# Rebalancing the end of the layer pipeline: residual sum of the last sequence moved to VectorE, and the slot step rescheduled for the closing iterations

A Trainium2 kernel in raw Bass, reviewed for correctness before it was run.

## The reference

~~~python
import numpy as np
import jax
import jax.numpy as jnp
def _softmax(x, axis=-1):
    return jax.nn.softmax(x, axis=axis)
def _gelu(x):
    return jax.nn.gelu(x, approximate=True)
def _silu(x):
    return jax.nn.silu(x)
def _sigmoid(x):
    return jax.nn.sigmoid(x)
def _layernorm(x, axis=-1, eps=1e-05):
    m = jnp.mean(x, axis=axis, keepdims=True)
    v = jnp.var(x, axis=axis, keepdims=True)
    return (x - m) / jnp.sqrt(v + eps)
def _scatter_add(tgt, idx, src, axis=0):
    return tgt.at[idx].add(src)
def _segment_sum(src, seg, n):
    return jax.ops.segment_sum(src, seg, n)
kernel_name = 'mk_seq_preln_d1_jaxref_r8_4e3b61'
def setup_inputs(seed: int=0):
    np.random.seed(seed)
    _w = jnp.asarray
    def _L0_attn_setup():
        import jax, jax.numpy as jnp
        import numpy as np
        T, N, D, H = (128, 32, 128, 128)
        LR = 0.001
        def _recon(params, z):
            W1, b1, W2, b2 = params
            h = jax.nn.gelu(z @ W1.T + b1, approximate=False)
            return z + h @ W2.T + b2
        key = jax.random.key(seed)
        ks = jax.random.split(key, 6)
        sd = 1.0 / np.sqrt(D)
        sh = 1.0 / np.sqrt(H)
        s4 = 1.0 / np.sqrt(H // 4)
        return {'in_seq': jax.random.normal(ks[0], (T, N, D), jnp.float32), 't_k': jax.random.normal(ks[1], (H, D), jnp.float32) * sd, 't_v': jax.random.normal(ks[2], (H, D), jnp.float32) * sd, 't_q': jax.random.normal(ks[3], (H, D), jnp.float32) * sd, 'W1': jax.random.normal(ks[4], (H // 4, H), jnp.float32) * sh, 'b1': jnp.zeros((H // 4,), jnp.float32), 'W2': jax.random.normal(ks[5], (H, H // 4), jnp.float32) * s4, 'b2': jnp.zeros((H,), jnp.float32)}
    _L0_attn_in = _L0_attn_setup()
    def _L0_ffn_setup():
        import math
        import jax
        import jax.numpy as jnp
        import numpy as np
        B, T, D = (1, 256, 128)
        H, KV, DH = (16, 4, 64)
        E, TOPK, DFF = (32, 4, 128)
        WINDOW = 128
        EPS = 1e-05
        ROPE_BASE = 150000.0
        ROPE_SCALE = 32.0
        def _rmsnorm(x, w):
            rms = jax.lax.rsqrt(jnp.mean(x * x, axis=-1, keepdims=True) + EPS)
            return w * (x * rms)
        def _apply_rope(x, sin, cos):
            x1, x2 = (x[..., ::2], x[..., 1::2])
            out = jnp.stack([x1 * cos - x2 * sin, x1 * sin + x2 * cos], axis=-1)
            return out.reshape(x.shape)
        key = jax.random.key(seed)
        ks = jax.random.split(key, 12)
        s = 0.02
        return {'x': jax.random.normal(ks[0], (B, T, D), jnp.float32), 'attn_norm_w': 1.0 + 0.02 * jax.random.normal(ks[1], (D,), jnp.float32), 'ffn_norm_w': 1.0 + 0.02 * jax.random.normal(ks[2], (D,), jnp.float32), 'qkv_w': s * jax.random.normal(ks[3], (D, H * DH + 2 * KV * DH), jnp.float32), 'qkv_b': s * jax.random.normal(ks[4], (H * DH + 2 * KV * DH,), jnp.float32), 'proj_w': s * jax.random.normal(ks[5], (H * DH, D), jnp.float32), 'proj_b': s * jax.random.normal(ks[6], (D,), jnp.float32), 'attn_sink': 0.5 * jax.random.normal(ks[7], (H,), jnp.float32), 'gate_w': s * jax.random.normal(ks[8], (D, E), jnp.float32), 'gate_b': s * jax.random.normal(ks[9], (E,), jnp.float32), 'W_up': s * jax.random.normal(ks[10], (E, D, 2 * DFF), jnp.float32), 'W_down': s * jax.random.normal(ks[11], (E, DFF, D), jnp.float32)}
    _L0_ffn_in = _L0_ffn_setup()
    _d = {'L0_attn_in_seq': _L0_attn_in['in_seq'], 'L0_attn_t_k': _L0_attn_in['t_k'], 'L0_attn_t_v': _L0_attn_in['t_v'], 'L0_attn_t_q': _L0_attn_in['t_q'], 'L0_attn_W1': _L0_attn_in['W1'], 'L0_attn_b1': _L0_attn_in['b1'], 'L0_attn_W2': _L0_attn_in['W2'], 'L0_attn_b2': _L0_attn_in['b2'], 'L0_ffn_attn_norm_w': _L0_ffn_in['attn_norm_w'], 'L0_ffn_ffn_norm_w': _L0_ffn_in['ffn_norm_w'], 'L0_ffn_qkv_w': _L0_ffn_in['qkv_w'], 'L0_ffn_qkv_b': _L0_ffn_in['qkv_b'], 'L0_ffn_proj_w': _L0_ffn_in['proj_w'], 'L0_ffn_proj_b': _L0_ffn_in['proj_b'], 'L0_ffn_attn_sink': _L0_ffn_in['attn_sink'], 'L0_ffn_gate_w': _L0_ffn_in['gate_w'], 'L0_ffn_gate_b': _L0_ffn_in['gate_b'], 'L0_ffn_W_up': _L0_ffn_in['W_up'], 'L0_ffn_W_down': _L0_ffn_in['W_down']}
    _x0 = _d['L0_attn_in_seq']
    _d['L0_attn_in_seq'] = jax.random.normal(jax.random.fold_in(jax.random.key(seed), 1), (16, 256, 128), dtype=_x0.dtype)
    del _x0
    return _d
def reference(L0_attn_in_seq, L0_attn_t_k, L0_attn_t_v, L0_attn_t_q, L0_attn_W1, L0_attn_b1, L0_attn_W2, L0_attn_b2, L0_ffn_attn_norm_w, L0_ffn_ffn_norm_w, L0_ffn_qkv_w, L0_ffn_qkv_b, L0_ffn_proj_w, L0_ffn_proj_b, L0_ffn_attn_sink, L0_ffn_gate_w, L0_ffn_gate_b, L0_ffn_W_up, L0_ffn_W_down):
    def _L0_attn_ref(in_seq, t_k, t_v, t_q, W1, b1, W2, b2):
        import jax, jax.numpy as jnp
        import numpy as np
        T, N, D, H = (128, 32, 128, 128)
        LR = 0.001
        def _recon(params, z):
            W1, b1, W2, b2 = params
            h = jax.nn.gelu(z @ W1.T + b1, approximate=False)
            return z + h @ W2.T + b2
        def loss_fn(params, z, y):
            return jnp.mean((_recon(params, z) - y) ** 2)
        def step(params, x):
            z = x @ t_k.T
            y = x @ t_v.T
            grads = jax.grad(loss_fn)(params, z, y)
            new_params = jax.tree_util.tree_map(lambda p, g: jax.lax.stop_gradient(p - LR * g), params, grads)
            out = _recon(new_params, x @ t_q.T)
            return (new_params, out)
        _, outs = jax.lax.scan(step, (W1, b1, W2, b2), in_seq)
        return outs
    def _L0_ffn_ref(x, attn_norm_w, ffn_norm_w, qkv_w, qkv_b, proj_w, proj_b, attn_sink, gate_w, gate_b, W_up, W_down):
        import math
        import jax
        import jax.numpy as jnp
        import numpy as np
        B, T, D = (1, 256, 128)
        H, KV, DH = (16, 4, 64)
        E, TOPK, DFF = (32, 4, 128)
        WINDOW = 128
        EPS = 1e-05
        ROPE_BASE = 150000.0
        ROPE_SCALE = 32.0
        def _rmsnorm(x, w):
            rms = jax.lax.rsqrt(jnp.mean(x * x, axis=-1, keepdims=True) + EPS)
            return w * (x * rms)
        def _apply_rope(x, sin, cos):
            x1, x2 = (x[..., ::2], x[..., 1::2])
            out = jnp.stack([x1 * cos - x2 * sin, x1 * sin + x2 * cos], axis=-1)
            return out.reshape(x.shape)
        Bx, Tx, Dx = x.shape
        h = _rmsnorm(x, attn_norm_w)
        qkv = h @ qkv_w + qkv_b
        q = qkv[..., :H * DH].reshape(Bx, Tx, H, DH).transpose(0, 2, 1, 3)
        k = qkv[..., H * DH:H * DH + KV * DH].reshape(Bx, Tx, KV, DH).transpose(0, 2, 1, 3)
        v = qkv[..., H * DH + KV * DH:].reshape(Bx, Tx, KV, DH).transpose(0, 2, 1, 3)
        pos = jnp.arange(Tx, dtype=jnp.float32) / ROPE_SCALE
        inv_freq = 1.0 / ROPE_BASE ** (jnp.arange(0, DH, 2, dtype=jnp.float32) / DH)
        freqs = pos[:, None] * inv_freq[None, :]
        sin, cos = (jnp.sin(freqs), jnp.cos(freqs))
        q = _apply_rope(q, sin, cos)
        k = _apply_rope(k, sin, cos)
        rep = H // KV
        k = jnp.repeat(k, rep, axis=1)
        v = jnp.repeat(v, rep, axis=1)
        logits = jnp.einsum('bhqd,bhkd->bhqk', q, k) / math.sqrt(DH)
        i = jnp.arange(Tx)[:, None]
        j = jnp.arange(Tx)[None, :]
        mask = (j > i) | (i - j > WINDOW)
        logits = jnp.where(mask, -jnp.inf, logits)
        lse = jax.nn.logsumexp(logits, axis=-1, keepdims=True)
        denom_log = jnp.logaddexp(lse, attn_sink.reshape(1, H, 1, 1))
        attn = jnp.exp(logits - denom_log)
        y = jnp.einsum('bhqk,bhkd->bhqd', attn, v)
        y = y.transpose(0, 2, 1, 3).reshape(Bx, Tx, H * DH)
        x = x + (y @ proj_w + proj_b)
        h2 = _rmsnorm(x, ffn_norm_w).reshape(Bx * Tx, Dx)
        glogits = h2 @ gate_w + gate_b
        topv, topi = jax.lax.top_k(glogits, TOPK)
        gw = jax.nn.softmax(topv, axis=-1)
        N = Bx * Tx
        combine = jnp.zeros((N, E), x.dtype).at[jnp.arange(N)[:, None], topi].add(gw)
        def body(acc, we):
            wu, wd, ce = we
            ug = h2 @ wu
            u, g = (ug[:, :DFF], ug[:, DFF:])
            return (acc + ce[:, None] * (jax.nn.silu(g) * u @ wd), None)
        y2, _ = jax.lax.scan(body, jnp.zeros_like(h2), (W_up, W_down, combine.T))
        return x + y2.reshape(Bx, Tx, Dx)
    x = L0_attn_in_seq
    x = x + _L0_attn_ref(_layernorm(x, axis=-1), L0_attn_t_k, L0_attn_t_v, L0_attn_t_q, L0_attn_W1, L0_attn_b1, L0_attn_W2, L0_attn_b2)
    x = x + _L0_ffn_ref(_layernorm(x, axis=-1), L0_ffn_attn_norm_w, L0_ffn_ffn_norm_w, L0_ffn_qkv_w, L0_ffn_qkv_b, L0_ffn_proj_w, L0_ffn_proj_b, L0_ffn_attn_sink, L0_ffn_gate_w, L0_ffn_gate_b, L0_ffn_W_up, L0_ffn_W_down)
    return x
_drawn_inputs = setup_inputs
def setup_inputs(seed=0):
    import zlib
    import numpy as np
    out = dict(_drawn_inputs(seed))
    spreads = {'L0_attn_b1': (0.0, 0.1), 'L0_attn_b2': (0.0, 0.1)}
    factors = {'L0_attn_t_k': 8.0,
     'L0_attn_t_v': 8.0,
     'L0_ffn_attn_norm_w': 8.0,
     'L0_ffn_ffn_norm_w': 8.0,
     'L0_ffn_qkv_w': 4.43,
     'L0_ffn_qkv_b': 8.0,
     'L0_ffn_proj_w': 4.651,
     'L0_ffn_proj_b': 6.765,
     'L0_ffn_attn_sink': 8.0,
     'L0_ffn_gate_w': 8.0,
     'L0_ffn_gate_b': 8.0,
     'L0_ffn_W_up': 8.0,
     'L0_ffn_W_down': 8.0}
    for name, (base, spread) in spreads.items():
        noise = np.random.default_rng([zlib.crc32(name.encode()), seed]).standard_normal(out[name].shape)
        drawn = base * np.exp(spread * noise) if base else spread * noise
        out[name] = jnp.asarray(drawn.astype(out[name].dtype))
    for name, factor in factors.items():
        out[name] = (out[name] * factor).astype(out[name].dtype)
    return out
~~~

## The kernel before

This version passed the check below.

Parts that the change does not touch are left out, as marked.

~~~python
from contextlib import ExitStack
import concourse.bass as bass
import concourse.mybir as mybir
F32 = mybir.dt.float32
BF16 = mybir.dt.bfloat16
I32 = mybir.dt.int32
U32 = mybir.dt.uint32
ALU = mybir.AluOpType
ACT = mybir.ActivationFunctionType
AX = mybir.AxisListType
P = 128
SEQS, TOK, D = 16, 256, 128
TPS = TOK // P
TILES = SEQS * TPS
HID = 32
LR = 0.001
GRAD_SCALE = -LR * 2.0 / (TOK * D)
HEADS, KV, DH = 16, 4, 64
PAIRS = HEADS // 2
HALF = DH // 2
QKV = (HEADS + 2 * KV) * DH
UNITS = 6
CHUNKS = 3 * TPS
EXPERTS, TOPK, DFF = 32, 4, 128
EPS = 1e-5
TINY = 1e-30
INV_SQRT_2PI = 0.3989422804014327
REGION = SEQS * TOK + P
MAX_TILES = 160
COLS = -(-MAX_TILES // P)
WIDE = D + 3 * TOPK
GROUP = 4
GROUPS = MAX_TILES // GROUP
TAIL = MAX_TILES - SEQS * TOK * TOPK // P
SPARE = MAX_TILES * P
CLEAR_ROWS = 4
CLEAR = P * CLEAR_ROWS
CLEARS = -(-REGION // CLEAR)
CLEAR_PARTS = 4
ROWS = EXPERTS * REGION + TAIL * P
# ... lines 41 to 56 left out
def send_pick(m, par, c):
    m["nc"].gpsimd.indirect_dma_start(
        m["xs"], bass.IndirectOffsetOnAxis(ap=m["slot"][:, par, c:c + 1], axis=0),
        m["h2"][:, par, c // TOPK, :], None).then_inc(m["sent"][par], 16)
def program(nc, a, out):
    with ExitStack() as ctx:
        def sb(name, shape, dt=F32):
            return ctx.enter_context(nc.sbuf_tensor(name, shape, dt))
# ... lines 65 to 90 left out
        m["xs"] = nc.dram_tensor("expert_rows", [ROWS, WIDE], F32, kind="Internal").ap()
        m["ys"] = nc.dram_tensor("expert_out", [SPARE + SEQS * TOK * TOPK, D], F32, kind="Internal").ap()
        m["h2"] = sb("h2", [P, 2, TPS, WIDE])
        m["slot"] = sb("slot", [P, 2, TPS * TOPK], U32)
        m["sent"] = [ctx.enter_context(nc.semaphore(f"sent_{k}")) for k in ("even", "odd")]
        m["before_f"] = sb("before_f", [P, P])
        m["bias_f"] = sb("bias_f", [NB_ROWS, NB // NB_ROWS])
        for n in ("cleared", "first_loaded", "fast_loaded", "x_loaded", "small_loaded", "attn_loaded", "moe_loaded", "tail_zeroed"):
            m[n] = ctx.enter_context(nc.semaphore(n))
        m["zeros"] = sb("zeros", [P, CLEAR_ROWS, WIDE])
        m["blank"] = [ctx.enter_context(nc.semaphore(f"blank{k}")) for k in range(CLEARS)]
# ... lines 102 to 104 left out
FIRST_LOADS, FAST_LOADS, X_LOADS, SMALL_LOADS, ATTN_LOADS, MOE_LOADS = 5, 5, 2, 9, 5, 2
NB = QKV + D + EXPERTS
NB_ROWS = 106
# ... lines 108 to 164 left out
def layers(m):
    nc, x, ident = m["nc"], m["x"], m["ident"]
    fast, fast2, b1 = m["fast"], m["fast2"], m["b1"]
    with ExitStack() as ctx:
        def sb(name, shape, dt=F32):
            return ctx.enter_context(nc.sbuf_tensor("l_" + name, shape, dt))
        def ps(name):
            return ctx.enter_context(nc.psum_tensor("l_" + name, [P, 512], F32))
# ... lines 173 to 201 left out
        yT = sb("yT", [P, 2, PAIRS, TOK])
        xx, x2, x2sq = (sb(n, [P, TPS, D]) for n in "xx x2 x2sq".split())
        ss, h2T = sb("ss", [P, TPS]), sb("h2T", [P, TOK])
        glog, top, idx = sb("glog", [P, TPS, EXPERTS]), sb("top", [P, TPS, 8]), sb("idx", [P, TPS, 8], U32)
# ... lines 206 to 214 left out
        names = (
# ... lines 216 to 218 left out
            "s_ps mx nm es_in es_out exped den rec normed t_ps probT y_ps yT "
            "proj_ps xx x2 ss rms2 h2 h2_ps h2T gate_ps glog top w_in wexp wrec idx idxf hot picked rank_ps "
            "place prod masksum slotf slot x_sum").split()
        s = {n: ctx.enter_context(nc.semaphore("l_" + n)) for n in names}
        block = ctx.enter_context(nc.Block())
        def live(k):
            return 0 <= k < SEQS
        def run(iteration, early=0, late=0):
            for n in range(-early, SEQS + 4 + late):
                iteration(n, n % 2)
        def chunk_bank(n, c):
            return score[2] if n == 2 and c % 2 == 1 else side_q
        def tile_of(q, t):
            return bass.ds(q * TPS + t, 1)
        def at_unit(n, par, u):
            A, p = n - 3, (par + 1) % 2
# ... lines 235 to 261 left out
        def _(pe):
# ... lines 263 to 316 left out
            def x_turn(n, par):
                F = n
# ... lines 319 to 327 left out
            def z_products(n, par):
                F, O = n, n - 1
# ... lines 330 to 339 left out
            def a_products(n, par):
                F, O = n, n - 1
# ... lines 342 to 350 left out
            def z_rows(n, par):
                F = n
# ... lines 353 to 360 left out
            def residual_cols(n, par):
                F = n
# ... lines 363 to 371 left out
            def residual_rows(n, par):
                F = n
# ... lines 374 to 382 left out
            def hidden_grad(n, par):
                F = n
# ... lines 385 to 392 left out
            def output(n, par):
                O = n - 1
# ... lines 395 to 404 left out
            def gradients(n, par):
                F, O = n, n - 1
# ... lines 407 to 419 left out
            def norm_turn(n, par):
                O = n - 1
# ... lines 422 to 431 left out
            def qkv(n, par, c):
                N = n - 2
# ... lines 434 to 449 left out
            def qk_turn(n, par, c):
                N = n - 2
# ... lines 452 to 459 left out
            def project(n, par, t, k):
                B = n - 4
# ... lines 462 to 473 left out
            def h2_turn(n, par):
                B = n - 4
# ... lines 476 to 481 left out
            def gate(n, par):
                B = n - 4
# ... lines 484 to 490 left out
            def ranks(n, par):
                B = n - 4
# ... lines 493 to 505 left out
            FOLDS = (8, 10, 11)
            def idle(n, par, u):
                if 0 <= n < 3:
                    keep_clock(1, turned[0])
                if n == 1 and u in FOLDS:
# ... lines 511 to 518 left out
                    if k == 2:
                        mm(turned[1][:, 0:EXPERTS], m["ones_bf"][:], m["bias3"][:, QKV + D:QKV + D + EXPERTS],
                           start=True, stop=True).then_inc(s["fold_ps"], 1)
                elif n == SEQS + 3:
                    keep_clock(1, score[2])
            def iteration(n, par):
# ... lines 525 to 596 left out
        def _(v):
            V = nc.vector
# ... lines 599 to 667 left out
            def a_bias(n, par):
                F, O = n, n - 1
# ... lines 670 to 675 left out
            def a_rows(n, par):
                F = n
# ... lines 678 to 686 left out
            def slope_pdf(n, par):
                F = n
# ... lines 689 to 700 left out
            def slope_cdf(n, par):
                F = n
# ... lines 703 to 712 left out
            def hidden_grad(n, par):
                F = n
# ... lines 715 to 719 left out
            def output(n, par):
                O = n - 1
                if not live(O):
                    return
                v.wait_ge(s["out_ps"], O + 1)
                xt = x[:, bass.ds(O * TPS, TPS), :]
                V.tensor_tensor(xt, tiles(side_f[:, 0:TOK]), xt, ALU.add).then_inc(s["x1"], 1)
                v.wait_ge(s["x1"], O + 1)
                for t in range(TPS):
# ... lines 729 to 732 left out
            def normed_rows(n, par):
                O = n - 1
# ... lines 735 to 740 left out
            def update(n, par):
                F = n
# ... lines 743 to 746 left out
                                       op0=ALU.mult, op1=ALU.add).then_inc(s["w"], 1)
                V.scalar_tensor_tensor(out=fast2[:], in0=side_f[:, P:2 * P], scalar=GRAD_SCALE,
                                       in1=fast2[:], op0=ALU.mult, op1=ALU.add).then_inc(s["w"], 1)
                V.scalar_tensor_tensor(out=b1[:], in0=side_f[:, 2 * P:2 * P + 1], scalar=GRAD_SCALE,
                                       in1=b1[:], op0=ALU.mult, op1=ALU.add).then_inc(s["w"], 1)
            def rope(n, par, c):
                N = n - 2
                if not live(N):
                    return
                t, heads = c % 2, (4 if c < 2 else 8)
                if n == 2 and c == 0:
                    v.wait_ge(m["attn_loaded"], ATTN_LOADS * 16)
                v.wait_ge(s["qkv_ps"], N * CHUNKS + c + 1)
                after(v, s["qk_ps"], N * CHUNKS + c - 1)
                src = chunk_bank(n, c)[:, 0:heads * DH].rearrange("p (h a f) -> p h a f", h=heads, a=2)
                cos = m["rope"][:, t, 0, :][:, None, None, :].broadcast_to([P, heads, 2, HALF])
                sin = m["rope"][:, t, 1, :][:, None, :].broadcast_to([P, heads, HALF])
                dc = t_cos[:, c % 2, 0:heads * DH].rearrange("p (h a f) -> p h a f", h=heads, a=2)
                dn = t_sin[:, c % 2, 0:heads * DH].rearrange("p (h a f) -> p h a f", h=heads, a=2)
                V.tensor_tensor(dc, src, cos, ALU.mult).then_inc(s["cos"], 1)
                V.scalar_tensor_tensor(out=dn[:, :, 0, :], in0=src[:, :, 1, :], scalar=-1.0, in1=sin,
                                       op0=ALU.mult, op1=ALU.mult).then_inc(s["sin"], 1)
                V.tensor_tensor(dn[:, :, 1, :], src[:, :, 0, :], sin, ALU.mult).then_inc(s["sin"], 1)
            def centred(n, par):
                B = n - 4
                if not live(B):
                    return
                for t in range(TPS):
                    V.tensor_scalar(xx[:, t, :], x[:, tile_of(B, t), :].squeeze(1), mean_all[:, tile_of(B, t)],
                                    rs_all[:, tile_of(B, t)], ALU.subtract, ALU.mult).then_inc(s["xx"], 1)
            def attended(n, par):
                B = n - 4
                if not live(B):
                    return
                v.wait_ge(s["xx"], TPS * B + TPS)
                after(v, s["x_sum"], B)
                v.wait_ge(s["proj_ps"], 4 * B + 4)
                V.tensor_tensor(x2[:], tiles(side_g[:, 0:TOK]), xx[:], ALU.add).then_inc(s["x2"], 1)
                v.wait_ge(s["x2"], B + 1)
                for t in range(TPS):
                    V.tensor_tensor_reduce(out=x2sq[:, t, :], in0=x2[:, t, :], in1=x2[:, t, :], scale=1.0,
                                           scalar=0.0, op0=ALU.mult, op1=ALU.add,
                                           accum_out=ss[:, t:t + 1]).then_inc(s["ss"], 1)
            def h2_rows(n, par):
                B = n - 4
                if not live(B):
                    return
                after(v, sent[par], (B - par) * (TPS * TOPK * 8))
                v.wait_ge(s["rms2"], 2 * B + 2)
                for t in range(TPS):
                    V.tensor_scalar(h2[:, par, t, 0:D], x2[:, t, :], ss[:, t:t + 1], None, ALU.mult).then_inc(s["h2"], 1)
                V.tensor_copy(h2[:, par, :, D + TOPK:D + 2 * TOPK], m["pick_row"][:, bass.ds(B * TPS, TPS), :])
            def pick(n, par):
                B = n - 4
                if not live(B):
                    return
                v.wait_ge(s["gate_ps"], B + 1)
                if B == 0:
                    v.wait_ge(s["folded"], 5)
                V.tensor_tensor(glog[:], side_g[:, 0:TPS * EXPERTS].rearrange("p (t e) -> p t e", t=TPS),
                                gate_b[:, None, :].broadcast_to([P, TPS, EXPERTS]), ALU.add).then_inc(s["glog"], 1)
                v.wait_ge(s["glog"], B + 1)
                for t in range(TPS):
                    V.max(top[:, t, :], glog[:, t, :]).then_inc(s["top"], 1)
                v.wait_ge(s["top"], TPS * B + TPS)
                V.tensor_scalar(ntop[:], top[:, :, 0], -1.0, None, ALU.mult).then_inc(s["w_in"], 1)
                for t in range(TPS):
                    V.max_index(idx[:, t, :], top[:, t, :], glog[:, t, :]).then_inc(s["idx"], 1)
            def one_hot(n, par):
                B = n - 4
                if not live(B):
                    return
                v.wait_ge(s["idx"], TPS * B + TPS)
                V.tensor_copy(idxf[:], idx[:]).then_inc(s["idxf"], 1)
                v.wait_ge(s["idxf"], B + 1)
                for t in range(TPS):
                    V.tensor_tensor(hot[:, t], m["iota_e"][:, None, :].broadcast_to([P, TOPK, EXPERTS]),
                                    idxf[:, t, 0:TOPK][:, :, None].broadcast_to([P, TOPK, EXPERTS]), ALU.is_equal) \
                        .then_inc(s["hot"], 1)
                v.wait_ge(s["hot"], TPS * B + TPS)
                with nc.allow_low_precision("sums of four 0/1 values, exact in bfloat16"):
                    for t in range(TPS):
                        V.tensor_reduce(picked[:, t, :], hot[:, t].rearrange("p k e -> p e k"), AX.X, ALU.add) \
                            .then_inc(s["picked"], 1)
            def places(n, par):
                B = n - 4
                if not live(B):
                    return
                v.wait_ge(s["rank_ps"], B + 1)
                V.tensor_tensor(place[:], side_g[:, 0:TPS * EXPERTS].rearrange("p (t e) -> p t e", t=TPS),
                                m["base_e"][:, None, :].broadcast_to([P, TPS, EXPERTS]), ALU.add) \
                    .then_inc(s["place"], 1)
                v.wait_ge(s["wexp"], TPS * B + TPS)
                V.reciprocal(wrec[:], wsum[:]).then_inc(s["wrec"], 1)
            def slots(n, par):
                B = n - 4
                if not live(B):
                    return
                v.wait_ge(s["prod"], B + 1)
                slotf = h2[:, par, :, D:D + TOPK]
                V.tensor_reduce(slotf, prod[:], AX.X, ALU.add).then_inc(s["slotf"], 1)
                v.wait_ge(s["wrec"], B + 1)
                V.tensor_tensor(h2[:, par, :, D + 2 * TOPK:WIDE], wexp[:],
                                wrec[:, :, None].broadcast_to([P, TPS, TOPK]), ALU.mult)
                v.wait_ge(s["slotf"], B + 1)
                V.tensor_copy(slot[:, par].rearrange("p (t k) -> p t k", t=TPS), slotf).then_inc(s["slot"], 1)
            def other_stats(n, k):
                if n != k // 5:
                    return
                if k == 0:
                    v.wait_ge(m["x_loaded"], X_LOADS * 16)
                input_stats(4 * k + 2, min(4 * k + 6, TILES))
            def folded_weights(k):
                cols = slice(k * 512, (k + 1) * 512)
                v.wait_ge(s["fold_ps"], k + 1)
                V.scalar_tensor_tensor(out=m["wqkv"][:, cols], in0=score[k][:], scalar=1.0 / P,
                                       in1=m["wqkv"][:, cols], op0=ALU.mult, op1=ALU.subtract).then_inc(s["folded"], 1)
            def prepared(n, u):
                if n == 1 and u == 0:
                    constants()
                    v.wait_ge(m["attn_loaded"], ATTN_LOADS * 16)
                    V.tensor_scalar(m["wqkv"][:], m["wqkv"][:], m["norms"][:, 0:1], -1.0, ALU.mult, ALU.mult) \
                        .then_inc(s["folded"], 1)
                if n == 1 and 1 <= u < 3:
                    folded_weights(u - 1)
                if n == 2 and u == 0:
                    folded_weights(2)
                    v.wait_ge(s["fold_ps"], 4)
                    V.tensor_copy(gate_b[:], turned[1][:, 0:EXPERTS]).then_inc(s["folded"], 1)
            def iteration(n, par):
                sinks(n, par, 0)
                x_norm(n, par)
                prepared(n, 0)
                recips(n - 1, 1 - par, 5)
                scaled(n - 1, 1 - par, 5, 0)
                rope(n, par, 0)
                scaled(n - 1, 1 - par, 5, 1)
                slots(n - 1, 1 - par)
                sums_out(n, par, 0)
                maxima(n, par, 1)
                recips(n, par, 0)
                shifts(n, par, 1)
                scaled(n, par, 0, 0)
                sinks(n, par, 1)
                scaled(n, par, 0, 1)
                rope(n, par, 1)
                a_bias(n, par)
                maxima(n, par, 2)
                shifts(n, par, 2)
                sums_out(n, par, 1)
                sinks(n, par, 2)
                recips(n, par, 1)
                centred(n, par)
                scaled(n, par, 1, 0)
                scaled(n, par, 1, 1)
                rope(n, par, 2)
                a_rows(n, par)
                other_stats(n, 0)
                attended(n, par)
                sums_out(n, par, 2)
                recips(n, par, 2)
                scaled(n, par, 2, 0)
                maxima(n, par, 3)
                shifts(n, par, 3)
                h2_rows(n, par)
                sinks(n, par, 3)
                slope_pdf(n, par)
                other_stats(n, 1)
                other_stats(n, 5)
                other_stats(n, 6)
                other_stats(n, 7)
                rope(n, par, 3)
                scaled(n, par, 2, 1)
                slope_cdf(n, par)
                other_stats(n, 2)
                maxima(n, par, 4)
                shifts(n, par, 4)
                sums_out(n, par, 3)
                hidden_grad(n, par)
                other_stats(n, 3)
                other_stats(n, 4)
                prepared(n, 1)
                sinks(n, par, 4)
                recips(n, par, 3)
                pick(n, par)
                scaled(n, par, 3, 0)
                scaled(n, par, 3, 1)
                rope(n, par, 4)
                maxima(n, par, 5)
                sums_out(n, par, 4)
                shifts(n, par, 5)
                sinks(n, par, 5)
                recips(n, par, 4)
                scaled(n, par, 4, 0)
                output(n, par)
                scaled(n, par, 4, 1)
                one_hot(n, par)
                rope(n, par, 5)
                maxima(n + 1, 1 - par, 0)
                shifts(n + 1, 1 - par, 0)
                if n == 0:
                    input_rows(1)
                update(n, par)
                prepared(n, 2)
                normed_rows(n, par)
                places(n, par)
                sums_out(n, par, 5)
            def input_stats(first, last):
                for t in range(first, last):
                    V.bn_stats(stats0[:, t, :], x[:, t, :]).then_inc(s["stat0"], 1)
                v.wait_ge(s["stat0"], first + last)
                for t in range(first, last):
                    V.bn_aggr(mv0[:, t, :], stats0[:, t, :]).then_inc(s["stat0"], 1)
            def constants():
                v.wait_ge(m["small_loaded"], SMALL_LOADS * 16)
                src = m["bias_f"]
                for k in range(3):
                    V.tensor_copy(part[:, k, :], src[:]).then_inc(s["part"], 1)
                    if k < 2:
                        v.wait_ge(s["part"], 2 * k + 1)
                        V.tensor_tensor(rest[:, k, :], src[:], part[:, k, :], ALU.subtract).then_inc(s["part"], 1)
                        v.wait_ge(s["part"], 2 * k + 2)
                        src = rest[:, k, :]
                V.tensor_copy(m["ident_bf"][:], ident[:])
                V.tensor_copy(m["mask2"][:], m["mask_f"][:, None, :].broadcast_to([P, 2, 2 * P]))
                V.tensor_copy(m["mask1"][:], m["mask_f"][:, None, P:].broadcast_to([P, 4, P]))
                V.tensor_copy(m["before"][:], m["before_f"][:])
                V.tensor_scalar(m["base_e"][:], m["iota_e"][:], float(REGION), None, ALU.mult)
                sinks = m["negsink"][:]
                V.tensor_scalar(sink_s[:], sinks.rearrange("p (j i h) -> p j h i", j=4, i=2), -1.0, None, ALU.mult)
                V.tensor_scalar(sink_f[:], sinks.rearrange("p (g i h) -> p g h i", g=2, i=4), -1.0, None, ALU.mult) \
                    .then_inc(s["constants"], 1)
                v.wait_ge(s["constants"], 1)
            V.memset(h[:], 0.0)
            V.memset(da[:], 0.0)
            V.memset(hT2[:], 0.0).then_inc(s["cleared"], 1)
            v.wait_ge(s["cleared"], 1)
            V.memset(hT2[HID:HID + 1, :, :], 1.0).then_inc(s["ready"], 1)
            v.wait_ge(m["first_loaded"], FIRST_LOADS * 16)
            v.wait_ge(m["fast_loaded"], FAST_LOADS * 16)
            V.tensor_tensor(dkvT[:], m["tkT"][:], m["tvT"][:], ALU.subtract).then_inc(s["ready"], 1)
            input_stats(0, TPS)
            input_rows(0)
            run(iteration, 1, 1)
        @block.scalar
        def _(act):
            A_ = nc.scalar
            def sink_terms(n, par, u):
                A, ap, u, done = at_unit(n, par, u)
                if not live(A):
                    return
                b, w = u % 2, len(unit(u)[0])
                act.wait_ge(s["es_in"], done)
                A_.activation(es[:, b, :, 0:w], es[:, b, :, 0:w], ACT.Exp).then_inc(s["es_out"], 1)
            def exps(n, par, u, h):
                A, ap, u, done = at_unit(n, par, u)
                if not live(A):
                    return
                b, w = u % 2, len(unit(u)[0])
# ... lines 1006 to 1034 left out
            def zT_out(n, par):
                F, O = n, n - 1
# ... lines 1037 to 1042 left out
            def gelus(n, par):
                F, O = n, n - 1
# ... lines 1045 to 1059 left out
            def hT_out(n, par):
                O = n - 1
# ... lines 1062 to 1066 left out
            def v_out(n, par, c):
                N = n - 2
# ... lines 1069 to 1073 left out
            def qk_out(n, par, c):
                N = n - 2
# ... lines 1076 to 1086 left out
            def h2T_out(n, par):
                B = n - 4
# ... lines 1089 to 1092 left out
            def weights(n, par):
                B = n - 4
# ... lines 1095 to 1139 left out
                take_probs(n, par, 3, 0)
                take_probs(n, par, 3, 1)
                qk_out(n, par, 4)
                exps(n, par, 5, 0)
                take_y(n, par, 3)
                weights(n, par)
                take_probs(n, par, 4, 0)
                sink_terms(n, par, 5)
                take_probs(n, par, 4, 1)
                exps(n, par, 5, 1)
                exps(n + 1, 1 - par, 0, 0)
                qk_out(n, par, 5)
                hT_out(n, par)
            run(iteration, 1, 1)
        @block.gpsimd
        def _(pool):
            g = nc.gpsimd
            def rope_add(n, par, c):
                N = n - 2
                if not live(N):
                    return
                w = (4 if c < 2 else 8) * DH
                pool.wait_ge(s["sin"], 2 * (N * CHUNKS + c) + 2)
                g.tensor_tensor(t_cos[:, c % 2, 0:w], t_cos[:, c % 2, 0:w], t_sin[:, c % 2, 0:w], ALU.add).then_inc(s["added"], 1)
            def norms(n, par):
                O = n - 1
                if not live(O):
                    return
                pool.wait_ge(s["stat"], 4 * O + 4)
                g.tensor_scalar(rs[:], mv[:, :, 1], EPS, None, ALU.add).then_inc(s["small"], 1)
                g.tensor_copy(mean_all[:, bass.ds(O * TPS, TPS)], mv[:, :, 0])
                pool.wait_ge(s["small"], O * 6 + 1)
                g.tensor_tensor(rs[:], rs[:], m["neghalf"][:, 0:TPS], ALU.pow).then_inc(s["small"], 1)
                pool.wait_ge(s["small"], O * 6 + 2)
                g.tensor_tensor(sq[:], rs[:], rs[:], ALU.mult).then_inc(s["small"], 1)
                g.tensor_copy(rs_all[:, bass.ds(O * TPS, TPS)], rs[:])
                pool.wait_ge(s["small"], O * 6 + 3)
                g.tensor_tensor(sq[:], sq[:], mv[:, :, 1], ALU.mult).then_inc(s["small"], 1)
                pool.wait_ge(s["small"], O * 6 + 4)
                g.tensor_scalar(sq[:], sq[:], EPS, None, ALU.add).then_inc(s["small"], 1)
                pool.wait_ge(s["small"], O * 6 + 5)
                g.tensor_tensor(sq[:], sq[:], m["neghalf"][:, 0:TPS], ALU.pow).then_inc(s["small"], 1)
                pool.wait_ge(s["small"], O * 6 + 6)
                g.tensor_tensor(rms[:], sq[:], rs[:], ALU.mult).then_inc(s["norms"], 1)
            def rms2(n, par):
                B = n - 4
                if not live(B):
                    return
                pool.wait_ge(s["ss"], B * 2 + 2)
                g.tensor_scalar(ss[:], ss[:], 1.0 / D, EPS, ALU.mult, ALU.add).then_inc(s["rms2"], 1)
                pool.wait_ge(s["rms2"], 2 * B + 1)
                g.tensor_tensor(ss[:], ss[:], m["neghalf"][:, 0:TPS], ALU.pow).then_inc(s["rms2"], 1)
                xt = x[:, bass.ds(B * TPS, TPS), :]
                g.tensor_tensor(xt, xt, x2[:], ALU.add).then_inc(s["x_sum"], 1)
            def spread(n, par):
                B = n - 4
                if not live(B):
                    return
                pool.wait_ge(s["place"], B + 1)
                g.tensor_tensor(prod[:], hot[:], place[:, :, None, :].broadcast_to([P, TPS, TOPK, EXPERTS]),
                                ALU.mult).then_inc(s["prod"], 1)
                for t in range(TPS):
                    after(pool, s["masksum"], TPS * B + t)
                    g.tensor_tensor(m["masksum"][:], m["masksum"][:], picked[:, t, :], ALU.add) \
                        .then_inc(s["masksum"], 1)
            def send(n, par, i):
                if n == SEQS + 3 and i > 1:
                    return
                dispatch(n, par, i)
            def last_sends(n, par):
                if n == SEQS + 3:
                    dispatch(n, par, 2)
                    dispatch(n, par, 3)
            def dispatch(n, par, i):
                B = n - 5
                if not live(B):
                    return
                if i == 0 and B * TOK % CLEAR == 0:
                    pool.wait_ge(m["blank"][B * TOK // CLEAR], CLEAR_PARTS * 16)
                if i == 0:
                    pool.wait_ge(s["h2"], TPS * B + TPS)
                    pool.wait_ge(s["slot"], B + 1)
                for c in range(2 * i, 2 * i + 2):
                    send_pick(m, 1 - par, c)
            def iteration(n, par):
                send(n, par, 0)
                send(n, par, 1)
                rope_add(n, par, 2)
                rms2(n, par)
                send(n, par, 2)
                last_sends(n, par)
                rope_add(n, par, 3)
                rope_add(n, par, 4)
                norms(n, par)
                rope_add(n, par, 5)
                send(n, par, 3)
                spread(n, par)
                rope_add(n + 1, 1 - par, 0)
                rope_add(n + 1, 1 - par, 1)
            g.memset(filler[:], 0.0).then_inc(s["filled"], 1)
            def input_scales(k, first, last):
                cols = slice(first, last)
                pool.wait_ge(s["stat0"], 2 * last)
                g.tensor_scalar(rstd0[:, cols], mv0[:, cols, 1], EPS, None, ALU.add).then_inc(s["rs0"], 1)
                pool.wait_ge(s["rs0"], 2 * k + 1)
                g.tensor_tensor(rstd0[:, cols], rstd0[:, cols], m["neghalf"][:, cols], ALU.pow).then_inc(s["rs0"], 1)
# ... lines 1246 to 1250 left out
def experts(m):
    nc, ident, x = m["nc"], m["ident"], m["x"]
    XT, FOUND = 6, 8
    AHEAD = 1
    BUFS, LOADS = 4, 2
    N = TILES // LOADS
    OUTS = SEQS * TOK * TOPK // P
    FINE = OUTS // 2
    READY = [0, 1, 2] + list(range(GROUP - 1, FINE, GROUP)) + list(range(FINE + 2 * GROUP - 1, OUTS, 2 * GROUP))
    ZEROED = -(-(OUTS + 1) // GROUP)
    SHIFT = P.bit_length() - 1
    with ExitStack() as ctx:
        def sb(name, shape, dt=F32):
            return ctx.enter_context(nc.sbuf_tensor("e_" + name, shape, dt))
        def ps(name, shape):
            return ctx.enter_context(nc.psum_tensor("e_" + name, shape, F32))
        def sem(name):
            return ctx.enter_context(nc.semaphore("e_" + name))
# ... lines 1269 to 1282 left out
        extra, ready_i = sb("extra", [1, len(READY)]), sb("ready_i", [1, len(READY)], I32)
        xt = sb("xt", [P, XT, GROUP, WIDE])
        xT, act, hid, hidT = (sb(n, [P, 2, GROUP, D]) for n in "xT act hid hidT".split())
        yo, dest = sb("yo", [P, OUTS + 1, D]), sb("dest", [P, OUTS + 1], U32)
# ... lines 1287 to 1306 left out
        def _(sp):
# ... lines 1308 to 1314 left out
            def load(g):
                first = rows_of.pop(g)
                if g == 0:
                    sp.wait_ge(m["tail_zeroed"], TAIL * 16)
                    sp.wait_ge(m["blank"][CLEARS - 1], CLEAR_PARTS * 16)
                    for par in range(2):
                        sp.wait_ge(m["sent"][par], SEQS // 2 * TPS * TOPK * 16)
                if g >= XT:
                    sp.wait_ge(s["xT_ps"], g - XT + 1)
                    sp.wait_ge(s["pick"], g - XT + 1)
                for j in range(GROUP):
                    sp.dma_start(xt[:, g % XT, j, :], m["xs"][bass.ds(first[j], P), :]).then_inc(arrived[g % XT], 16)
            for g in range(AHEAD):
                find_rows(g)
# ... lines 1329 to 1341 left out
        def _(pool):
            g_ = nc.gpsimd
            for c in range(TPS * TOPK):
                send_pick(m, (SEQS - 1) % 2, c)
            pool.wait_ge(s["counted"], 1)
            ready = []
# ... lines 1348 to 1350 left out
            for t in range(OUTS):
                if t == 0 or t - 1 in READY:
                    hold(pool, s["yo"], ready[min(k for k, b in enumerate(READY) if b >= t)], s["held"])
                g_.indirect_dma_start(m["ys"], bass.IndirectOffsetOnAxis(ap=dest[:, t:t + 1], axis=0),
                                      yo[:, t, :], None).then_inc(sent[t % GROUP], 16)
        @block.vector
        def _(v):
# ... lines 1358 to 1406 left out
            step(V.scalar_tensor_tensor(out=part[:], in0=edge_t[0:1, 1, :], scalar=float(-P), in1=begins[0:1, :],
                                        op0=ALU.mult, op1=ALU.add))
            step(V.tensor_scalar(part[:], part[:], 0.0, float(SEQS * TOK * TOPK), ALU.is_equal, ALU.mult))
            step(V.tensor_tensor(part[:], part[:], begins[0:1, :], ALU.add))
            every = [1, len(READY), EXPERTS]
# ... lines 1412 to 1427 left out
            def find(g):
                if not live(g):
                    return
                info = xt[:, g % XT, :, D:WIDE].rearrange("p j (a k) -> p j a k", k=TOPK)
                v.wait_ge(arrived[g % XT], (g // XT + 1) * GROUP * 16)
                V.tensor_tensor(eq[:], info[:, :, 0, :],
                                own[:, g * GROUP:(g + 1) * GROUP][:, :, None].broadcast_to([P, GROUP, TOPK]),
                                ALU.is_equal).then_inc(s["eq"], 1)
            def find_products(g):
                if not live(g):
                    return
                info = xt[:, g % XT, :, D:WIDE].rearrange("p j (a k) -> p j a k", k=TOPK)
                v.wait_ge(s["eq"], g + 1)
                V.tensor_tensor(pick[:], info[:, :, 1:3, :], eq[:, :, None, :].broadcast_to([P, GROUP, 2, TOPK]),
# ... lines 1442 to 1460 left out
            def added_up(g):
# ... lines 1462 to 1467 left out
                for j in range(GROUP):
                    p = g * GROUP + j
                    to = yo[:, bass.ds(at[j], 1), :]
                    after(v, s["yo"], 2 * p - 1)
                    V.scalar_tensor_tensor(out=to, in0=p_y[g % 2][:, None, j * P:(j + 1) * P], scalar=mine[:, g % FOUND, j, 1:2],
                                           in1=to, op0=ALU.mult, op1=ALU.add).then_inc(s["yo"], 1)
                    after(v, s["yo"], 2 * p)
                    V.tensor_tensor(dest[:, bass.ds(at[j], 1)], mine[:, g % FOUND, j, 0:1], dest[:, bass.ds(at[j], 1)],
                                    ALU.add).then_inc(s["yo"], 1)
            for g in range(-1, GROUPS + 2):
# ... lines 1478 to 1496 left out
        def _(act_):
            A = nc.scalar
# ... lines 1499 to 1538 left out
        def _(pe):
# ... lines 1540 to 1570 left out
            def turn_x(g):
# ... lines 1572 to 1575 left out
                for j in range(GROUP):
                    ins = tr(p_x[:, j * P:(j + 1) * P], xt[:, g % XT, j, 0:D], ident[:])
                ins.then_inc(s["xT_ps"], 1)
            def up(g):
# ... lines 1580 to 1583 left out
                for j in range(GROUP):
                    ins = mm(p_up[g % 2][:, j, :], xT[:, g % 2, j, :],
                             m["wup"][:, bass.ds(expert(g, j) * (2 * DFF), 2 * DFF)], start=True, stop=True)
                ins.then_inc(s["up_ps"], 1)
            def turn_hidden(g):
# ... lines 1589 to 1595 left out
            def down(g):
# ... lines 1597 to 1600 left out
                for j in range(GROUP):
                    ins = mm(p_y[g % 2][:, j * P:(j + 1) * P], hidT[:, g % 2, j, :],
                             m["wdown"][:, bass.ds(expert(g, j) * D, D)], start=True, stop=True)
                ins.then_inc(s["y_ps"], 1)
            for g in range(-1, GROUPS + 2):
# ... lines 1606 to 1610 left out
def _layout(v):
# ... lines 1612 to 1624 left out
    return {
        "x": g["L0_attn_in_seq"].reshape(SEQS * TOK, D),
        "tkT": g["L0_attn_t_k"].T, "tvT": g["L0_attn_t_v"].T, "tqT": g["L0_attn_t_q"].T,
        "W1T": g["L0_attn_W1"].T, "b1": g["L0_attn_b1"].reshape(HID, 1),
# ... lines 1629 to 1638 left out
        "iota_e": np.arange(EXPERTS, dtype=f),
        "pick_row": (SPARE + np.arange(SEQS * TOK * TOPK)).reshape(-1, TOPK).astype(f),
        "row_id": (i + P * np.arange(MAX_TILES)[None, :]).astype(f),
        "tile_id": (i + P * np.arange(COLS)[None, :]).astype(f),
        "digits": np.where(i // GROUP == np.arange(P // GROUP)[None, :], EXPERTS ** (i % GROUP), 0).astype(f),
    }
def kernel(**inputs):
# ... lines 1646 to 1650 left out
    a = {k[3:]: nc.dram_tensor(k, v.shape, mybir.dt.from_np(v.dtype), kind="ExternalInput").ap()
         for k, v in arrays.items()}
    out = nc.dram_tensor("out_x", [SEQS * TOK, D], F32, kind="ExternalOutput").ap()
    program(nc, a, out)
    r = run_bass_kernel_spmd(nc, [arrays], core_ids=[0])
    return r.results[0]["out_x"].reshape(SEQS, TOK, D)
~~~

## The change

The closing iterations leave GpSimd busy with scatters while VectorE has little left to do. For the last sequence the change moves the residual sum `x + x2` from GpSimd to VectorE, right after the h2 rows are written. It also runs `slots` at the end of iteration `SEQS + 2` instead of inside the next iteration, so that the scatters GpSimd issues in iteration `SEQS + 3` find their slot indices ready earlier.

~~~diff
--- before.py
+++ after.py
@@ -795,8 +795,11 @@
                 v.wait_ge(s["rms2"], 2 * B + 2)
                 for t in range(TPS):
                     V.tensor_scalar(h2[:, par, t, 0:D], x2[:, t, :], ss[:, t:t + 1], None, ALU.mult).then_inc(s["h2"], 1)
                 V.tensor_copy(h2[:, par, :, D + TOPK:D + 2 * TOPK], m["pick_row"][:, bass.ds(B * TPS, TPS), :])
+                if B == SEQS - 1:
+                    xt = x[:, bass.ds(B * TPS, TPS), :]
+                    V.tensor_tensor(xt, xt, x2[:], ALU.add)
             def pick(n, par):
                 B = n - 4
                 if not live(B):
                     return
@@ -880,9 +883,10 @@
                 recips(n - 1, 1 - par, 5)
                 scaled(n - 1, 1 - par, 5, 0)
                 rope(n, par, 0)
                 scaled(n - 1, 1 - par, 5, 1)
-                slots(n - 1, 1 - par)
+                if n < SEQS + 3:
+                    slots(n - 1, 1 - par)
                 sums_out(n, par, 0)
                 maxima(n, par, 1)
                 recips(n, par, 0)
                 shifts(n, par, 1)
@@ -949,8 +953,10 @@
                 update(n, par)
                 prepared(n, 2)
                 normed_rows(n, par)
                 places(n, par)
+                if n == SEQS + 2:
+                    slots(n, par)
                 sums_out(n, par, 5)
             def input_stats(first, last):
                 for t in range(first, last):
                     V.bn_stats(stats0[:, t, :], x[:, t, :]).then_inc(s["stat0"], 1)
@@ -1188,10 +1194,11 @@
                 pool.wait_ge(s["ss"], B * 2 + 2)
                 g.tensor_scalar(ss[:], ss[:], 1.0 / D, EPS, ALU.mult, ALU.add).then_inc(s["rms2"], 1)
                 pool.wait_ge(s["rms2"], 2 * B + 1)
                 g.tensor_tensor(ss[:], ss[:], m["neghalf"][:, 0:TPS], ALU.pow).then_inc(s["rms2"], 1)
-                xt = x[:, bass.ds(B * TPS, TPS), :]
-                g.tensor_tensor(xt, xt, x2[:], ALU.add).then_inc(s["x_sum"], 1)
+                if B < SEQS - 1:
+                    xt = x[:, bass.ds(B * TPS, TPS), :]
+                    g.tensor_tensor(xt, xt, x2[:], ALU.add).then_inc(s["x_sum"], 1)
             def spread(n, par):
                 B = n - 4
                 if not live(B):
                     return
~~~

## The check

The check is the build for the chip, then a run in the instruction-level simulator with its race detector on. The run must end, and the outputs must be finite and agree with the reference within bounds. The ways it can end:

A. it passes
B. a data race: two accesses to the same memory (SBUF, PSUM or DRAM) that nothing orders, a PSUM bank conflict among them
C. a semaphore race: a wait that different increments can meet, or an increment or clear that is not ordered with a wait and can change what the wait sees
D. deadlock or hang: instructions wait on each other for ever, whether the build finds the cycle, the simulator stops, or the run times out
E. NaN or inf turns up in an output or on the way
F. wrong values: finite, but they differ from the reference by more than the check allows
G. a read of memory that was never written or still holds another tile's data, or an access out of bounds
H. the build refuses the kernel: no space, an operand or instruction that the hardware rules do not allow, or a check of the builder such as low-precision accumulation
I. the chip stops the program with an error

## The review, before the run

**Residual sum on VectorE.** Safe.
- For B = 15 `attended` has already waited on `v.wait_ge(s["x2"], B + 1)`, so x2 is complete.
- x for this sequence was last written by VectorE in `output`, which waits on `x1`. `centred` reads it earlier, and `attended` has waited on `xx` for those reads.
- GpSimd skips exactly this B through `if B < SEQS - 1`, so there is one writer.
- `x_sum` now ends at 15. The visible wait, `after(v, s["x_sum"], B)`, needs at most 15.
- The sum has no increment of its own. The experts phase is a later Block and already relied on that boundary for `slot`, which its first sends use without a wait.

**Early slots for B = 14.** Safe.
- At n = 18 VectorE waits for `prod` ≥ 15.
- GpSimd reaches `spread(18)` after sending B = 13, which needs `slot` ≥ 14, given at the start of vector iteration 18. It then needs `place` ≥ 15, given by `places(18)` just before.
- `wrec` ≥ 15 also comes from `places(18)`. There is no cycle.
- h2 and slot parity 0 were freed by the `sent` wait in `h2_rows(14)`.

**Trip count of slots.** This is the least trusted place.
- The vector engine ends with `run(iteration, 1, 1)`, so n runs from -1 to 20.
- The old call `slots(n - 1, 1 - par)` handled B = n - 5, so B = 15 was handled at n = 20, the late trip.
- The new guard `if n < SEQS + 3` drops n = 19, which the early call replaces. It drops n = 20 as well.
- The early call `if n == SEQS + 2: slots(n, par)` covers B = 18 - 4 = 14, not 15.
- So `slots` runs 15 times, for B = 0..14, and never for B = 15.

**Does anything hang?** Probably not.
- `s["slot"]` stops at 15. The GpSimd wait for 16 would sit in `dispatch` at n = 20.
- Sequence 15 is instead sent in `experts`, by `send_pick(m, (SEQS - 1) % 2, c)`, with no wait. The load expects 8 × 8 × 16 = 1024 per parity, which fits only if `dispatch` never sends B = 15.

**What gets sent.**
- Parity 1 of h2 holds B = 15's rows and `pick_row`, but B = 13's slot columns and expert weights. `slot[:, 1]` holds B = 13's indices.
- The 1024 rows sent for sequence 15 therefore overwrite sequence 13's rows in `expert_rows`. They are ordered after the originals: `h2_rows(15)` waits for `sent[1]` ≥ 14 × 64 = 896, all seven earlier odd sequences.
- The rows reserved for sequence 15 stay at their cleared zeros. The counts still include it, because `masksum` is updated in `spread`.

**Downstream.**
- For overwritten rows `find` matches, since the stale slot equals `own`. Their destination is B = 15's pick rows, so sequence 13's 1024 rows of `expert_out` get no writer.
- For zero rows `eq` is 0 and the pick is 0. If `dest` starts at zero, as its accumulation suggests, they scatter zeros to row 0 of `expert_out`.
- `expert_out` is an Internal DRAM tensor. No visible line clears it; the old design appears to fill every pick row exactly once. The final sum for sequence 13 then reads never-written DRAM, which the simulator holds as NaN.
- Sequence 15 would be finite but wrong: wrong experts and sequence 13's weights.

**Which symptom comes first.**
- NaN reaching the final additions and sequence 13's output is the most direct.
- Several unordered scatters also hit row 0. The Trainium skill's DMA page says that two DMAs on one queue are not ordered, so a detector that follows indirect addresses could report a race first.
- The read could also be classed as uninitialised memory. If hidden code fills the tensor, plain wrong values remain.

**Other checks.** Shapes and dtypes of the new `tensor_tensor` equal those GpSimd used. No PSUM bank is touched differently.

Chances: A 2%, B 16%, C 1%, D 4%, E 54%, F 9%, G 13%, H 1%, I 0%.

Forecast: E.

## The result

The version failed with a data race.

~~~text
RaceCondition: Single-core race (core 0)
WRITE(expert_out) without proper synchronization with prior op WRITE(expert_out) that updates e_sent1 to 16, but this WRITE only waited on e_sent1 >= 0. Both are SDMA packets (numbered per (queue, engine) ring, over the whole run, in the order their producers registered them): prior is packets on SWDGE queue 0 (qPoolDynamic) engines 8,9,10,15 (#129 on engine 0); current is packets on SWDGE queue 0 (qPoolDynamic) engines 8,9,10,11,12,13,14,15 (#134 on engine 0): the two DMAs spray these bytes over their engines differently (or the simulator does not know which engine moves which byte of one of  [cut]
Prior Instruction I-13784 :  PL DMACopy out=[dt.float32@expert_out_set:[[128, 36864], [1, 128]]] in=[dt.float32@e_yo_set+128:[[16512, 128], [1, 128]], dt.uint32@e_dest_set+1:[[129, 128], [1, 1]], R[Pool_last_index_13782]] queue=qPoolDynamic mode=Copy oob_is_err=True cce_op=AluOpType.bypass single_packet=False ant_dge_precooked=False  update:S[e_sent1]+=16
Current Instruction I-13805 :  PL DMACopy out=[dt.float32@expert_out_set:[[128, 36864], [1, 128]]] in=[dt.float32@e_yo_set+768:[[16512, 128], [1, 128]], dt.uint32@e_dest_set+6:[[129, 128], [1, 1]], R[Pool_last_index_13803]] queue=qPoolDynamic mode=Copy oob_is_err=True cce_op=AluOpType.bypass single_packet=False ant_dge_precooked=False  update:S[e_sent2]+=16
~~~

## The repair

A later version passed the same check. Against the failing version:

~~~diff
--- before.py
+++ after.py
@@ -878,19 +878,19 @@
                     V.tensor_copy(gate_b[:], turned[1][:, 0:EXPERTS]).then_inc(s["folded"], 1)
             def iteration(n, par):
                 sinks(n, par, 0)
                 x_norm(n, par)
                 prepared(n, 0)
                 recips(n - 1, 1 - par, 5)
                 scaled(n - 1, 1 - par, 5, 0)
                 rope(n, par, 0)
                 scaled(n - 1, 1 - par, 5, 1)
-                if n < SEQS + 3:
+                if n != SEQS + 3:
                     slots(n - 1, 1 - par)
                 sums_out(n, par, 0)
                 maxima(n, par, 1)
                 recips(n, par, 0)
                 shifts(n, par, 1)
                 scaled(n, par, 0, 0)
                 sinks(n, par, 1)
                 scaled(n, par, 0, 1)
                 rope(n, par, 1)
~~~

## Why

**The fault.** The change makes the VectorE step `slots` miss the last sequence.

VectorE ends with `run(iteration, 1, 1)`, and `run` loops over `range(-early, SEQS + 4 + late)`, so n goes from -1 to 20. Inside `slots`, `B = n - 4`. The old call `slots(n - 1, 1 - par)` therefore served B = n - 5: it was live for n = 5 to 20 and covered B = 0 to 15.

The failing version has two calls:
- `if n < SEQS + 3:` keeps the old call for n = 5 to 18, which gives B = 0 to 13.
- `if n == SEQS + 2:` adds `slots(n, par)` at n = 18, which gives B = 14.

Trip 19 is rightly skipped, because its B = 14 has already been done. Trip 20 carried B = 15 and is skipped as well. `slots` runs 15 times instead of 16.

**From there to the message.** `experts` sends the last sequence with `send_pick(m, (SEQS - 1) % 2, c)`, using parity 1. Those slot indices and weights are still sequence 13's. Sequence 15's rows therefore land in sequence 13's places in `expert_rows`, and the places reserved for sequence 15 get no row.

A reserved place without a row holds zeros from the clearing, so its looked-up destination is 0. If `dest` starts at zero, which the accumulation into it suggests, the scatter sends such rows to row 0 of `expert_out`.

The two instructions named are scatters from the loop `for t in range(OUTS):`. The offsets `e_dest_set+1` and `e_dest_set+6` are columns t = 1 and t = 6. `e_yo_set+128` and `e_yo_set+768` agree, at 128 values per column. Their semaphores agree too: 1 % GROUP is 1 (`e_sent1`) and 6 % GROUP is 2 (`e_sent2`).

No visible wait in that loop orders one scatter after another, which is why the tool reports that the second "only waited on e_sent1 >= 0". The loop is the same in the version that passed. It is safe only while all destinations differ, and the missed step breaks that.

**The repair.** One line decides it: `if n != SEQS + 3:` in place of `if n < SEQS + 3:`. Trip 19 is still skipped. Trip 20 runs `slots(19, 1)`, which is B = 15. Every sequence again gets its slots once, and `s["slot"]` reaches 16.

This is a cure: it restores the right indices and weights, adds no wait between scatters, and leaves the scatter loop alone.

**Not involved.** The residual sum on VectorE, the `if B < SEQS - 1` guard on GpSimd and the early call at `SEQS + 2` all remain in the version that passed.

**Not settled.** The report does not name the shared row, so row 0 is inferred. The initial value of `dest` is not printed. What the output would have held had the run gone on is not run.

## On a chip

Yes: by the code, sequence 15 would be routed with sequence 13's indices and weights and would overwrite sequence 13's rows in `expert_rows`, so both sequences should come out wrong (not run). The Trainium skill's "DMA: Bandwidth & Descriptors" says that DMAs are not ordered by sharing a queue, so which scatter's data stays in a shared row would be undefined as well; if that row is row 0, it lies below `SPARE`, outside the pick rows, and the misrouting is the greater harm.

## The review in hindsight

The review found the cause: `slots` "runs 15 times, for B = 0..14, and never for B = 15". It also expected that "Several unordered scatters also hit row 0"; the report confirms a collision, though not the row. It gave B 16% and chose E.

The step that went wrong is "NaN reaching the final additions and sequence 13's output is the most direct". It ranked the symptoms by how directly they reach the output instead of by when they occur. The final additions, whose code is not printed, need the results in `expert_out`, so colliding scatters should come before any read of a row that none of them wrote.

The doubt it kept open was whether the detector follows indirect addresses. The passing version could have narrowed it. That version has the same loop of scatters into the one tensor `expert_out`, with no visible wait between them, and it passes with the race detector on. A detector that treated each scatter as touching the whole tensor should have objected there. So it either compares the rows really addressed or leaves such pairs unchecked, and in the first case a repeated row would be reported at the second scatter. The report, which names columns 1 and 6 and no nearer pair, fits the first.

## What to carry to other kernels

When one trip of a pipelined step is moved earlier, list the item served by every trip before and after, through the late drain trips. A guard such as `n < X` removes trip X and all later trips, while `n != X` removes trip X alone.
Where unordered scatters rely on distinct indices, a fault that repeats an index can show first as a write race, before the wrong data is read. The Trainium skill's "DMA: Bandwidth & Descriptors" gives the completion semaphore as the ordering that a kernel author has between DMAs.
